# A change to a kernel

A Trainium2 kernel in Tile for eight cores. Each change is traced through the code before it is run; then its result is given, and at the end why.

## The inputs

From the reference program:

~~~python
kernel_name = 'mk_seq_preln_d2_jaxref_r8_7814f9'
~~~

The reference program's inputs, by name, type and shape, before any split over the cores:

~~~text
L0_attn_x: bfloat16 [8, 512, 128]
L0_attn_w: bfloat16 [384, 128]
L0_attn_w_out: bfloat16 [128, 128]
L0_ffn_router_w: bfloat16 [8, 128]
L0_ffn_w1: bfloat16 [8, 128, 512]
L0_ffn_b1: bfloat16 [8, 512]
L0_ffn_w2: bfloat16 [8, 512, 128]
L0_ffn_b2: bfloat16 [8, 128]
L1_attn_w_attn: bfloat16 [128, 144]
L1_attn_w_proj: bfloat16 [128, 128]
L1_ffn_w_freq_real: bfloat16 [128, 128]
L1_ffn_w_freq_imag: bfloat16 [128, 128]
L1_ffn_bias: bfloat16 [128]
~~~

## The kernel

This version passes the check below.

~~~python
import numpy as np
import ml_dtypes
import concourse.bass as bass
from concourse import mybir
F32 = mybir.dt.float32
BF = mybir.dt.bfloat16
ALU = mybir.AluOpType
ACT = mybir.ActivationFunctionType
AX = mybir.AxisListType
SCALE = float(1.0 / np.sqrt(8.0))
CAP = 129
def input_shard_spec():
    return {"L0_attn_x": (("core_a", "core_b", "hbm"), None, None)}
def _consts():
    n = 128
    i = np.arange(n)
    ident = np.eye(n)
    tri = (i[:, None] <= i[None, :]).astype(np.float64)
    ones = np.ones((n, n))
    blk = (i[:, None] // 8 == i[None, :] // 8).astype(np.float64)
    blk16 = (i[:, None] // 16 == i[None, :] // 16).astype(np.float64)
    ang = 2 * np.pi * ((i[:, None] * i[None, :]) % n) / n
    c, s = np.cos(ang), np.sin(ang)
    tri64 = np.zeros((n, n))
    tri64[:, :64] = (i[:, None] % 64 <= np.arange(64)[None, :])
    cen = np.eye(n) - 1.0 / n
    return np.concatenate([ident, tri, ones, blk, blk16, c, s, -s, tri64, cen], axis=1).astype(ml_dtypes.bfloat16)
def _fconsts():
    p = np.arange(128)
    hm = ((p[:, None] // 8) % 4 == np.arange(4)[None, :]).astype(np.float32)
    kk = ((p % 16) + 1).astype(np.float32)[:, None]
    iota9 = np.broadcast_to(np.arange(-1, 8, dtype=np.float32)[None, :], (128, 9))
    m16 = (np.arange(32)[None, :] // 16 == (p[:, None] % 32) // 16).astype(np.float32)
    selc = ((p[:, None] // 16 == np.arange(8)[None, :]) & (p[:, None] % 16 == 0)).astype(np.float32)
    mh = np.full((128, 4), -0.5, np.float32)
    return np.concatenate([hm, kk, selc, mh, np.eye(128, dtype=np.float32), np.ones((128, 128), np.float32), iota9, m16, -mh], axis=1).astype(np.float32)
def kernel(tc, ins, outs):
    nc = tc.nc
    out = outs[0]
    V, S, P, G = nc.vector, nc.scalar, nc.tensor, nc.gpsimd
    cdram = nc.inline_tensor(_consts(), name="cbf")
    fdram = nc.inline_tensor(_fconsts(), name="cf32")
    S.preload_act_table_set("natural_log_exp_and_others")
    with tc.sbuf_pool(name="c", bufs=1) as cp, tc.sbuf_pool(name="w", bufs=2) as wp, \
            tc.psum_pool(name="ps", bufs=1) as pp:
        xb = cp.tile([128, 4, 128], BF, name="xb")
        xv = ins["L0_attn_x"][:, :, :].rearrange("b (c p) d -> p (b c) d", p=128)
        nc.sync.dma_start(out=xb[:, 0:2, :], in_=xv[:, 0:2, :])
        nc.scalar.dma_start(out=xb[:, 2:4, :], in_=xv[:, 2:4, :])
        cs = cp.tile([128, 10 * 128], BF, name="cs")
        nc.sync.dma_start(out=cs[:], in_=cdram[:, :])
        w0 = cp.tile([128, 3, 128], BF, name="w0")
        nc.scalar.dma_start(out=w0[:], in_=ins["L0_attn_w"][:, :].rearrange("(k p) d -> p k d", p=128))
        cf = cp.tile([128, 318], F32, name="cf")
        nc.sync.dma_start(out=cf[:], in_=fdram[:, :])
        wout = cp.tile([128, 128], BF, name="wout")
        nc.sync.dma_start(out=wout[:], in_=ins["L0_attn_w_out"][:, :])
        rw = cp.tile([8, 128], BF, name="rw")
        nc.sync.dma_start(out=rw[:], in_=ins["L0_ffn_router_w"][:, :])
        W1r = [cp.tile([128, 4, 512], BF, name=f"w1r{g}") for g in range(2)]
        W1b = [cp.tile([128, 4, 512], BF, name=f"w1b{g}") for g in range(2)]
        W1 = [cp.tile([128, 4, 512], BF, name=f"w1_{g}") for g in range(2)]
        W2 = [cp.tile([128, 4, 4, 128], BF, name=f"w2_{g}") for g in range(2)]
        w1d = ins["L0_ffn_w1"]
        wat = cp.tile([128, 144], BF, name="wat")
        nc.sync.dma_start(out=wat[:], in_=ins["L1_attn_w_attn"][:, :])
        wpr = cp.tile([128, 128], BF, name="wpr")
        nc.sync.dma_start(out=wpr[:], in_=ins["L1_attn_w_proj"][:, :])
        wfr = cp.tile([128, 2, 128], BF, name="wfr")
        nc.sync.dma_start(out=wfr[:, 0, :], in_=ins["L1_ffn_w_freq_real"][:, :])
        nc.sync.dma_start(out=wfr[:, 1, :], in_=ins["L1_ffn_w_freq_imag"][:, :])
        fb = cp.tile([128, 128], BF, name="fb")
        nc.sync.dma_start(out=fb[:], in_=ins["L1_ffn_bias"].rearrange("(o d) -> o d", o=1).to_broadcast([128, 128]))
        for g in range(2):
            es = slice(4 * g, 4 * g + 4)
            nc.sync.dma_start(out=W1r[g][:], in_=w1d[es, :, :].rearrange("e d h -> d e h"))
            nc.sync.dma_start(out=W1b[g][:], in_=w1d[es, 127, :][None, :, :].to_broadcast([128, 4, 512]))
            nc.sync.dma_start(out=W1[g][127:128, :, :], in_=ins["L0_ffn_b1"][es, :][None, :, :])
        for g in range(2):
            es = slice(4 * g, 4 * g + 4)
            nc.sync.dma_start(out=W2[g][:], in_=ins["L0_ffn_w2"][es, :, :].rearrange("e (p k) d -> p e k d", k=4))
        b2 = cp.tile([32, 4, 128], BF, name="b2")
        G.memset(b2[:], 0.0)
        for c in range(4):
            nc.sync.dma_start(out=b2[8 * c:8 * c + 8, c, :], in_=ins["L0_ffn_b2"][:, :])
        ident, tri, ones, blk, blk16, Cc, Sc, Sn, tri64, cen = (cs[:, 128 * i:128 * i + 128] for i in range(10))
        tri64 = tri64[:, 0:64]
        hm = cf[:, 0:4]
        kk = cf[:, 4:5]
        selc = cf[:, 5:13]
        mh = cf[:, 13:17]
        idf = cf[:, 17:145]
        onesf = cf[:, 145:273]
        iota9 = cf[:, 273:282]
        m16 = cf[:, 282:314]
        ph = cf[:, 314:315]
        def mm(shape=(128, 512), dt=F32):
            return pp.tile(list(shape), dt, name="mm", tag="ch", bufs=3)
        def wt(shape=(128, 512)):
            return pp.tile(list(shape), F32, name="wt", tag="w", bufs=1)
        def unit(shape=(128, 2, 4, 128)):
            return pp.tile(list(shape), F32, name="u", tag="u", bufs=2)
        def sm(shape, dt=F32, name="t", bufs=4):
            return wp.tile(list(shape), dt, name=name, tag=name, bufs=bufs)
        xn1 = cp.tile([128, 4, 128], BF, name="xn1")
        xn2 = cp.tile([128, 4, 128], BF, name="xn2")
        G.memset(xn2[:, :, 127:128], 1.0)
        xnT = cp.tile([128, 4, 128], BF, name="xnT")
        kTx = cp.tile([128, 4, 128], BF, name="kTx")
        kTm = [cp.tile([128, 4, 128], BF, name=f"kTm{i}") for i in range(4)]
        Kt = cp.tile([128, 4, 128], BF, name="Kt")
        Vt = cp.tile([128, 4, 128], BF, name="Vt")
        qsT = cp.tile([128, 4, 128], BF, name="qsT")
        x1 = cp.tile([128, 4, 128], F32, name="x1")
        x2 = cp.tile([128, 4, 128], F32, name="x2")
        xn2T = cp.tile([128, 4, 128], BF, name="xn2T")
        sc = cp.tile([128, 4, 8], F32, name="sc")
        Va = cp.tile([128, 4, 9], BF, name="Va")
        G.memset(Va[:], 1.0)
        def stats(srcs):
            k = len(srcs)
            mv = sm([128, k, 2], name=f"mv{k}")
            for i, s in enumerate(srcs):
                st = sm([128, 6], name="st")
                V.bn_stats(out=st[:], in_=s)
                V.bn_aggr(out=mv[:, i, :], in_=st[:])
            return mv
        def ln(srcs, dsts, n=128, mv=None):
            k = len(srcs)
            mv = mv or stats(srcs)
            ve = sm([128, k], name=f"ve{k}")
            V.tensor_scalar(out=ve[:, :, None], in0=mv[:, :, 1:2], scalar1=1e-5, scalar2=None, op0=ALU.add)
            rs = sm([128, k], name=f"rs{k}")
            G.tensor_tensor(out=rs[:], in0=ve[:], in1=mh[:, 0:k], op=ALU.pow)
            for i, (s, d) in enumerate(zip(srcs, dsts or [])):
                V.tensor_scalar(out=d[:, 0:n], in0=s[:, 0:n], scalar1=mv[:, i, 0:1], scalar2=rs[:, i:i + 1], op0=ALU.subtract, op1=ALU.mult)
            return mv, ve, rs
        def transp(srcs, dst, eng):
            t = mm((128, 4, 128), BF)
            for i, s in enumerate(srcs):
                P.transpose(t[:, i, :], s, ident)
            (S.copy if eng is S else V.tensor_copy)(out=dst, in_=t[:, 0:len(srcs), :])
        wT = cp.tile([128, 3, 128], BF, name="wT")
        transp([w0[:, k, :] for k in range(3)], wT[:], S)
        rq = cp.tile([128, 4, 16], F32, name="rq")
        HF = [dict(hf=h, c2=slice(2 * h, 2 * h + 2), cc=[2 * h, 2 * h + 1]) for h in range(2)]
        def p1_ln(H):
            ln([xb[:, c, :] for c in H["cc"]], [xn1[:, c, :] for c in H["cc"]])
        def p1_proj(H):
            c2 = H["c2"]
            transp([xn1[:, c, :] for c in H["cc"]], xnT[:, c2, :], S)
            m = mm()
            P.matmul(m[:, 0:256], lhsT=wT[:, 1, :], rhs=xnT[:, c2, :].rearrange("p a b -> p (a b)"), start=True, stop=True)
            u = H["u"] = unit((128, 2, 512))
            for i, c in enumerate(H["cc"]):
                P.matmul(u[:, i, 0:384], lhsT=xnT[:, c, :], rhs=wT[:].rearrange("p a b -> p (a b)"), start=True, stop=True)
            S.activation(out=kTx[:, c2, :].rearrange("p a b -> p (a b)"), in_=m[:, 0:256], func=ACT.Exp, scale=SCALE)
        def p1_soft(H):
            c2, u = H["c2"], H["u"]
            ke = sm([128, 2, 128], BF, name="ke", bufs=2)
            S.activation(out=ke[:], in_=u[:, :, 128:256], func=ACT.Exp, scale=SCALE)
            q3 = u[:, :, 0:128].rearrange("p c (h l) -> p c h l", l=8)
            qm = sm([128, 2, 16], name="qm", bufs=2)
            V.tensor_reduce(out=qm[:], in_=q3, axis=AX.X, op=ALU.max)
            qe = H["qe"] = sm([128, 2, 16, 8], name="qe", bufs=2)
            V.tensor_tensor(out=qe[:], in0=q3, in1=qm[:, :, :, None].to_broadcast([128, 2, 16, 8]), op=ALU.subtract)
            V.tensor_scalar(out=Kt[:, c2, :], in0=ke[:], scalar1=1e-6, scalar2=None, op0=ALU.add)
            S.activation(out=qe[:], in_=qe[:], func=ACT.Exp, scale=SCALE)
            S.copy(out=Vt[:, c2, :], in_=u[:, :, 256:384])
        def p1_norm(H):
            c2, qe = H["c2"], H["qe"]
            kn = mm()
            for i, c in enumerate(H["cc"]):
                for c3 in range(c + 1):
                    P.matmul(kn[:, i * 128:(i + 1) * 128], lhsT=(tri if c3 == c else ones), rhs=Kt[:, c3, :], start=(c3 == 0), stop=(c3 == c))
            lk = H["lk"] = sm([128, 256], name="lk", bufs=2)
            S.activation(out=lk[:], in_=kn[:, 0:256], func=ACT.Ln)
            S.activation(out=lk[:], in_=lk[:], func=ACT.Exp, scale=-1.0)
            for i in range(4):
                V.tensor_scalar(out=kTm[i][:, c2, :], in0=kTx[:, c2, :], scalar1=1e-6, scalar2=hm[:, i:i + 1], op0=ALU.add, op1=ALU.mult)
            qs = sm([128, 2, 128], BF, name="qs", bufs=2)
            V.tensor_tensor(out=qs[:].rearrange("p a b -> p (a b)"), in0=qe[:].rearrange("p c h l -> p (c h l)"), in1=lk[:], op=ALU.mult)
            transp([qs[:, i, :] for i in range(2)], qsT[:, c2, :], S)
            qsum = sm([128, 2, 16], name="qsum", bufs=2)
            V.tensor_reduce(out=qsum[:], in_=qe[:], axis=AX.X, op=ALU.add)
            V.reciprocal(out=rq[:, c2, :], in_=qsum[:])
        for st in (p1_ln, p1_proj, p1_soft, p1_norm):
            for H in HF:
                st(H)
        lk = HF[1]["lk"]
        dum = cp.tile([1, 2], F32, name="dum")
        rwd = cp.tile([8, 128], F32, name="rwd")
        rwh = cp.tile([8, 2, 128], BF, name="rwh")
        rw127 = cp.tile([8, 1], F32, name="rw127")
        G.tensor_copy(out=rw127[:], in_=rw[:, 127:128])
        G.tensor_scalar(out=rwd[:], in0=rw[:], scalar1=rw127[:, 0:1], scalar2=None, op0=ALU.subtract)
        G.tensor_copy(out=rwh[:, 0, :], in_=rwd[:])
        G.tensor_tensor(out=rwh[:, 1, :], in0=rwd[:], in1=rwh[:, 0, :], op=ALU.subtract)
        t = mm((128, 4, 128), BF)
        rwT = cp.tile([128, 2, 8], BF, name="rwT")
        for i in range(2):
            P.transpose(t[:, i, 0:8], rwh[:, i, :], ident[0:8, 0:8])
        V.tensor_copy(out=rwT[:], in_=t[:, 0:2, 0:8])
        for e in range(8):
            G.tensor_tensor(out=W1[e // 4][0:127, e % 4, :], in0=W1r[e // 4][0:127, e % 4, :], in1=W1b[e // 4][0:127, e % 4, :], op=ALU.subtract)
        def l0_units(H):
            H["A"] = []
            for c in H["cc"]:
                A = wp.tile([128, 4, 4, 128], BF, name="A", tag="A", bufs=5)
                H["A"].append(A)
                for g in range(2):
                    u = unit()
                    for i in range(4):
                        for jj in range(2):
                            j = 2 * g + jj
                            P.matmul(u[:, jj, i, :], lhsT=kTm[i][32 * j:32 * j + 32, c, :], rhs=qsT[32 * j:32 * j + 32, c, :], start=True, stop=True)
                    uf = u[:].rearrange("p j i t -> p (j i) t")
                    af = A[:, 2 * g:2 * g + 2, :, :].rearrange("p j i t -> p (j i) t")
                    tm = tri[:, None, :].to_broadcast([128, 8, 128])
                    if g == 0 and c == H["cc"][0]:
                        V.tensor_tensor(out=af, in0=uf, in1=tm, op=ALU.mult)
                    else:
                        S.copy(out=af, in_=uf)
                        if H["hf"] == 0:
                            V.tensor_tensor(out=af, in0=af, in1=tm, op=ALU.mult)
                        else:
                            G.affine_select(out=af, in_=af, pattern=[[0, 8], [1, 128]], compare_op=ALU.is_ge, fill=0.0, base=0, channel_multiplier=-1)
        def l0_out(H):
            hf, c2 = H["hf"], H["c2"]
            st = wt((128, 4, 128))
            n0 = 0 if hf else 1
            for k in range(n0, 2):
                c = 2 * hf + k
                for c3 in range(c):
                    P.matmul(st[:, k, :], lhsT=Kt[:, c3, :], rhs=Vt[:, c3, :], start=(c3 == 0), stop=(c3 == c - 1))
            Sb = sm([128, 2, 128], BF, name="Sb", bufs=2)
            V.tensor_tensor(out=Sb[:, n0:, :], in0=st[:, n0:2, :], in1=blk[:, None, :].to_broadcast([128, 2 - n0, 128]), op=ALU.mult)
            y = wt((128, 2, 128))
            first = True
            for ci in range(2):
                c = 2 * hf + ci
                if ci >= n0:
                    P.matmul(y[:, ci, :], lhsT=qsT[:, c, :], rhs=Sb[:, ci, :], start=first, stop=False, skip_group_check=True)
                    first = False
                for h in range(16):
                    P.matmul(y[:, ci, 8 * h:8 * h + 8], lhsT=H["A"][ci][:, h // 4, h % 4, :], rhs=Vt[:, c, 8 * h:8 * h + 8], start=first, stop=(h == 15), skip_group_check=True)
                    first = False
            yb = sm([128, 2, 128], BF, name="yb2", bufs=2)
            V.tensor_tensor(out=yb[:].rearrange("p c (h l) -> p c h l", l=8), in0=y[:].rearrange("p c (h l) -> p c h l", l=8), in1=rq[:, c2, :, None].to_broadcast([128, 2, 16, 8]), op=ALU.mult)
            yT = sm([128, 2, 128], BF, name="yT2", bufs=2)
            transp([yb[:, 0, :], yb[:, 1, :]], yT[:], V if hf else S)
            m = mm((128, 2, 128))
            for ci in range(2):
                P.matmul(m[:, ci, :], lhsT=ident, rhs=xb[:, 2 * hf + ci, :], start=(ci == 0), stop=False, skip_group_check=True)
            for ci in range(2):
                P.matmul(m[:, ci, :], lhsT=yT[:, ci, :], rhs=wout[:], start=False, stop=True, skip_group_check=True)
            H["mv"] = stats([m[:, ci, :] for ci in range(2)])
            S.copy(out=x1[:, c2, :], in_=m[:])
        scr = cp.tile([128, 4, 8, 16], F32, name="scr")
        def router(H):
            hf, c2, cc_ = H['hf'], H['c2'], H['cc']
            ln([x1[:, c, :] for c in cc_], [xn2[:, c, :] for c in cc_], n=127, mv=H['mv'])
            transp([xn2[:, c, :] for c in cc_], xn2T[:, c2, :], V if hf else S)
        def router_b(H):
            hf, c2, cc_ = H['hf'], H['c2'], H['cc']
            m = mm()
            for i, c in enumerate(cc_):
                for k in range(2):
                    P.matmul(m[:, 8 * i:8 * i + 8], lhsT=xn2T[:, c, :], rhs=rwT[:, k, :], start=(k == 0), stop=(k == 1))
            lg = m[:, 0:16].rearrange("p (c e) -> p c e", e=8)
            rm = sm([128, 2], name="rm")
            V.tensor_reduce(out=rm[:], in_=lg, axis=AX.X, op=ALU.max)
            z = sm([128, 2, 8], name="z")
            V.tensor_tensor(out=z[:], in0=lg, in1=rm[:, :, None].to_broadcast([128, 2, 8]), op=ALU.subtract)
            S.activation(out=z[:], in_=z[:], func=ACT.Tanh, scale=0.5)
            dn = sm([128, 2, 8], name="dn")
            V.tensor_scalar(out=dn[:], in0=z[:], scalar1=-1.0, scalar2=1.0, op0=ALU.mult, op1=ALU.add)
            V.reciprocal(out=dn[:], in_=dn[:])
            V.scalar_tensor_tensor(out=z[:], in0=z[:], scalar=1.0, in1=dn[:], op0=ALU.add, op1=ALU.mult)
            V.tensor_reduce(out=rm[:], in_=z[:], axis=AX.X, op=ALU.add)
            V.reciprocal(out=rm[:], in_=rm[:])
            V.tensor_tensor(out=sc[:, c2, :], in0=z[:], in1=rm[:, :, None].to_broadcast([128, 2, 8]), op=ALU.mult)
            H['scr'] = V.tensor_copy(out=scr[:, c2, :, :], in_=sc[:, c2, :, None].to_broadcast([128, 2, 8, 16]))
        def router_c(H):
            hf, c2, cc_ = H['hf'], H['c2'], H['cc']
            for c in cc_:
                P.transpose(pT[:, c * 128:(c + 1) * 128], scr[:, c, :, :].rearrange("p e k -> p (e k)"), idf)
            with tc.issue_after(HF[1]['scr'].ins):
                V.tensor_copy(out=pr[:, hf * 256:hf * 256 + 256], in_=pT[:, hf * 256:hf * 256 + 256])
        wkr = cp.tile([128, 16, 8], BF, name="wkr")
        G.tensor_copy(out=wkr[:], in_=wat[:, None, 128:136].to_broadcast([128, 16, 8]))
        hmb = cp.tile([128, 4, 128], BF, name="hmb")
        G.tensor_copy(out=hmb[:], in_=hm[:, :, None].to_broadcast([128, 4, 128]))
        AT = cp.tile([128, 128], BF, name="AT")
        BT = cp.tile([128, 128], BF, name="BT")
        Mf = cp.tile([128, 128], BF, name="Mf")
        m = mm()
        P.matmul(m[:, 0:128], lhsT=wfr[:, 0, :], rhs=Cc, start=True, stop=False)
        P.matmul(m[:, 0:128], lhsT=wfr[:, 1, :], rhs=Sc, start=False, stop=True)
        S.mul(AT[:], m[:, 0:128], 1.0 / 128)
        m = mm()
        P.matmul(m[:, 0:128], lhsT=wfr[:, 1, :], rhs=Cc, start=True, stop=False)
        P.matmul(m[:, 0:128], lhsT=wfr[:, 0, :], rhs=Sn, start=False, stop=True)
        S.mul(BT[:], m[:, 0:128], 1.0 / 128)
        m = mm()
        P.matmul(m[:, 0:128], lhsT=AT[:], rhs=Cc, start=True, stop=False)
        P.matmul(m[:, 0:128], lhsT=BT[:], rhs=Sn, start=False, stop=True)
        S.copy(out=Mf[:], in_=m[:, 0:128])
        Mc = cp.tile([128, 128], BF, name="Mc")
        m = mm()
        P.matmul(m[:, 0:128], lhsT=cen, rhs=Mf[:], start=True, stop=True)
        S.copy(out=Mc[:], in_=m[:, 0:128])
        wpT = cp.tile([128, 1, 128], BF, name="wpT")
        transp([wpr[:]], wpT[:], S)
        WP = cp.tile([128, 2, 128], BF, name="WP")
        G.tensor_copy(out=WP[:, 0, :], in_=wpr[:])
        m = mm()
        P.matmul(m[:, 0:128], lhsT=wpT[:, 0, :], rhs=Mc[:], start=True, stop=True)
        S.copy(out=WP[:, 1, :], in_=m[:, 0:128])
        l0_units(HF[0])
        l0_out(HF[0])
        l0_units(HF[1])
        S.activation(out=dum[:, 0:1], in_=HF[1]['A'][1][0:1, 2, 0, 0:1], func=ACT.Gelu)
        l0_out(HF[1])
        pr = cp.tile([128, 512], F32, name="pr")
        pT = wt()
        hT = [[cp.tile([128, 4, 256], BF, name=f"hT{e}_{hf}") for hf in range(2)] for e in range(8)]
        def gelu(hf, pre={}, post={}):
            xr = xn2T[:, 2 * hf:2 * hf + 2, :].rearrange("p a b -> p (a b)")
            for e in range(8):
                for f in pre.get(e, []):
                    f()
                u = unit((128, 4, 256))
                w1e = W1[e // 4][:, e % 4, :].rearrange("d (p k) -> d k p", k=4)
                for k in range(4):
                    P.matmul(u[:, k, :], lhsT=w1e[:, k, :], rhs=xr, start=True, stop=True)
                S.activation(out=hT[e][hf][:], in_=u[:], func=ACT.Gelu)
                for f in post.get(e, []):
                    f()
        tk = pT
        CH = [None] * 4
        def moe_mm(c, gs=(0, 1), lazy=False):
            us = [(mm if c == 0 or (c, g) in ((1, 0), (2, 0)) else wt)((128, 4, 128))[:] if g in gs else None for g in range(2)]
            def one(g, e, k):
                P.matmul(us[g][:, e, :], lhsT=hT[4 * g + e][c // 2][:, k, (c % 2) * 128:(c % 2) * 128 + 128], rhs=W2[g][:, e, k, :], start=(k == 0), stop=(k == 3))
            todo = [(g, e, k) for g in gs for e in range(4) for k in range(4)]
            if lazy:
                return us, [lambda a=a: one(*a) for a in todo]
            for a in todo:
                one(*a)
            return us
        us0, q0 = [None, None], None
        def fill0(g):
            u_, q = moe_mm(0, (g,), lazy=True)
            us0[g] = u_[g]
            return q
        qa = [lambda a=a: P.matmul(us0[0][:, a // 4, :], lhsT=hT[a // 4][0][:, a % 4, 0:128], rhs=W2[0][:, a // 4, a % 4, :], start=(a % 4 == 0), stop=(a % 4 == 3)) for a in range(16)]
        qa.insert(0, lambda: fill0(0))
        H0, H1 = HF
        with tc.manual_schedule(engines={mybir.EngineType.PE}):
            router(H0)
            router_b(H0)
            gelu(0, {}, {1: [lambda: router(H1)], 2: [lambda: router_b(H1)], 4: [lambda: router_c(H0)],
                         5: qa[0:5], 6: qa[5:9] + [lambda: router_c(H1)], 7: qa[9:17]})
        junk = cp.tile([128, 512], F32, name="junk")
        junk2 = cp.tile([128, 512], F32, name="junk2")
        thf = cp.tile([128, 1], F32, name="thf")
        def c1(name):
            return cp.tile([128, 1], F32, name=name)
        def count(th):
            cnt = sm([128, 1], name="cnt")
            V.tensor_scalar(out=junk[:], in0=pr[:], scalar1=th[:, 0:1], scalar2=None, op0=ALU.is_ge, op1=ALU.add, accum_out=cnt[:])
            cT = sm([128, 32], name="cT")
            V.transpose(out=cT[:], in_=cnt[:, 0:1].to_broadcast([128, 32]))
            cM = sm([128, 32], name="cM")
            n = sm([128, 1], name="n")
            V.scalar_tensor_tensor(out=cM[:], in0=cT[:], scalar=CAP - 0.5, in1=m16, op0=ALU.is_ge, op1=ALU.mult, accum_out=n[:])
            return cT, n
        def axpy(out, a, x, y):
            V.scalar_tensor_tensor(out=out[:], in0=x, scalar=a, in1=y, op0=ALU.mult, op1=ALU.add)
            return out
        with tc.issue_after(HF[1]['scr'].ins):
            mvp = stats([pr[:, 0:256]])
        sg, wa, wb, lo0, th1, b2_, lo1, th2, b3_, hi = (c1(f"q{i}") for i in range(10))
        G.tensor_tensor(out=sg[:], in0=mvp[:, 0, 1:2], in1=ph, op=ALU.pow)
        V.tensor_scalar(out=wa[:], in0=sg[:], scalar1=2.0 / 17.0, scalar2=None, op0=ALU.mult)
        axpy(lo0, -0.33, sg[:], mvp[:, 0, 0:1])
        axpy(th1, wa[:, 0:1], kk, lo0[:])
        G.tensor_scalar(out=wb[:], in0=wa[:], scalar1=1.0 / 16.0, scalar2=None, op0=ALU.mult)
        axpy(b2_, wb[:, 0:1], kk, lo0[:])
        _, n1 = count(th1)
        axpy(th2, wa[:, 0:1], n1[:], b2_[:])
        axpy(lo1, wa[:, 0:1], n1[:], lo0[:])
        V.tensor_tensor(out=b3_[:], in0=lo1[:], in1=wb[:], op=ALU.add)
        cT, n2 = count(th2)
        axpy(hi, wb[:, 0:1], n2[:], b3_[:])
        jk = V.scalar_tensor_tensor(out=junk[:], in0=pr[:], scalar=hi[:, 0:1], in1=pr[:], op0=ALU.is_lt, op1=ALU.mult)
        cl = sm([128, 32], name="cl")
        G.tensor_scalar(out=cl[:], in0=cT[:], scalar1=CAP - 0.5, scalar2=None, op0=ALU.is_lt)
        G.tensor_tensor(out=cl[:], in0=cl[:], in1=m16, op=ALU.mult)
        G.tensor_tensor(out=cl[:], in0=cl[:], in1=cT[:], op=ALU.mult)
        cnh = sm([128, 8], name="cnh")
        with tc.issue_after(jk.ins):
            V.max(out=cnh[:], in_=cl[:])
        m8 = sm([128, 8], name="m8")
        V.max(out=m8[:], in_=junk[:])
        oh9 = sm([128, 9], name="oh9")
        G.tensor_scalar(out=oh9[:], in0=iota9, scalar1=cnh[:, 0:1], scalar2=CAP - 1.0, op0=ALU.add, op1=ALU.is_equal)
        oh = sm([128, 8], name="oh")
        G.tensor_tensor(out=oh[:], in0=oh9[:, 0:8], in1=oh9[:, 1:9], op=ALU.add)
        oh2 = sm([128, 8], name="oh2")
        V.scalar_tensor_tensor(out=oh2[:], in0=oh[:], scalar=0.5, in1=m8[:], op0=ALU.mult, op1=ALU.mult, accum_out=thf[:])
        thD = sm([128, 8], name="thD")
        V.tensor_scalar(out=thD[:], in0=selc, scalar1=thf[:, 0:1], scalar2=None, op0=ALU.mult)
        m = tk[:, 64:72]
        gates = cp.tile([128, 4, 8], F32, name="gates")
        gatb = cp.tile([128, 4, 8], BF, name="gatb")
        msk = cp.tile([128, 4, 8], F32, name="msk")
        gTb = cp.tile([32, 128], BF, name="gTb")
        def moe_gT(ps):
            P.transpose(ps, gatb[:].rearrange("p c e -> p (c e)"), ident)
            V.tensor_copy(out=gTb[:], in_=ps)
        TB = [None] * 4
        slow = [False]
        def moe_gate(c, us, gs=(0, 1)):
            if TB[c] is None:
                TB[c] = sm([128, 8, 128], BF, name="tb", bufs=3)
            tb = TB[c]
            for g in gs:
                if g == 0 and c == 2 and not slow[0]:
                    for e in range(4):
                        S.activation(out=tb[:, e, :], in_=us[g][:, e, :], func=ACT.Copy, scale=gates[:, c, e:e + 1])
                else:
                    V.tensor_tensor(out=tb[:, 4 * g:4 * g + 4, :], in0=us[g], in1=gates[:, c, 4 * g:4 * g + 4, None].to_broadcast([128, 4, 128]), op=ALU.mult)
        def moe_acc(c):
            ch = CH[c] = pp.tile([128, 512], F32, name="ch", tag="ch", bufs=3)
            P.matmul(ch[:, 0:128], lhsT=gTb[:], rhs=b2[:, c, :], start=True, stop=False, skip_group_check=True)
            for e in range(8):
                P.matmul(ch[:, 0:128], lhsT=ident, rhs=TB[c][:, e, :], start=False, stop=(e == 7), skip_group_check=True)
            V.tensor_tensor(out=x2[:, c, :], in0=ch[:, 0:128], in1=x1[:, c, :], op=ALU.add)
            LN3[c] = ln([x2[:, c, :]], [xn3[:, c, :]])
        LN3 = [None] * 4
        late = [None]
        xn3 = cp.tile([128, 4, 128], BF, name="xn3")
        xn3T = cp.tile([128, 4, 128], BF, name="xn3T")
        q1T = cp.tile([128, 4, 128], BF, name="q1T")
        k1m = cp.tile([128, 4, 4, 128], BF, name="k1m")
        wid = [128, 128, 128, 130]
        og = [cp.tile([128, wid[c]], BF, name=f"og{c}") for c in range(4)]
        every = [cp.tile([128, 8, wid[c]], BF, name=f"every{c}") for c in range(4)]
        G.memset(og[3][:, 128:130], 0.0)
        fs = cp.tile([128, 5], F32, name="fs")
        xM = cp.tile([128, 4, 128], F32, name="xM")
        def prep_T(c):
            xT = CH[c][:].bitcast(BF)[:, 800:928]
            P.transpose(xT, xn3[:, c, :], ident)
            V.tensor_copy(out=xn3T[:, c, :], in_=xT)
        def prep_qk(c):
            ch = CH[c]
            mv, ve, rs = LN3[c]
            P.matmul(ch[:, 0:128], lhsT=wkr[:].rearrange("p a b -> p (a b)"), rhs=xn3T[:, c, :], start=True, stop=True, skip_group_check=True)
            P.matmul(ch[:, 144:272], lhsT=wat[:, 0:128], rhs=xn3T[:, c, :], start=True, stop=True, skip_group_check=True)
            P.matmul(ch[:, 480:488], lhsT=xn3T[:, c, :], rhs=wat[:, 136:144], start=True, stop=True, skip_group_check=True)
            P.matmul(ch[:, 272:400], lhsT=xn3T[:, c, :], rhs=Mc[:], start=True, stop=True, skip_group_check=True)
            kr = sm([128, 128], BF, name="kr", bufs=2)
            V.tensor_copy(out=kr[:], in_=ch[:, 0:128])
            S.copy(out=q1T[:, c, :], in_=ch[:, 144:272])
            late[0] = V.tensor_tensor(out=k1m[:, c, :, :], in0=hmb[:], in1=kr[:, None, :].to_broadcast([128, 4, 128]), op=ALU.mult)
            V.tensor_copy(out=Va[:, c, 0:8], in_=ch[:, 480:488])
            sd = sm([128, 1], name="sd")
            G.tensor_tensor(out=sd[:], in0=ve[:], in1=rs[:], op=ALU.mult)
            S.activation(out=xM[:, c, :], in_=ch[:, 272:400], func=ACT.Copy, scale=sd[:, 0:1])
        U = [(c, sb, g) for c in range(4) for sb in [c] + list(range(c)) for g in range(2)]
        N = len(U)
        PT = [None] * N
        def score(n, shift=None):
            c, sb, g = U[n]
            u = unit()
            for i in range(4):
                for jj in range(2):
                    j = 2 * g + jj
                    P.matmul(u[:, jj, i, :], lhsT=k1m[32 * j:32 * j + 32, sb, i, :], rhs=q1T[32 * j:32 * j + 32, c, :], start=True, stop=shift is None, skip_group_check=shift is not None)
                    if shift:
                        P.matmul(u[:, jj, i, :], lhsT=shift[0][:, 4 * j + i, :], rhs=shift[1][:], start=False, stop=True, skip_group_check=True)
            Pt = PT[n] = wp.tile([128, 8, 128], BF, name="Pt", tag="Pt", bufs=8)
            S.activation(out=Pt[:], in_=u[:].rearrange("p j i t -> p (j i) t"), func=ACT.Exp, scale=SCALE)
            if sb == c:
                if g == 0 or shift:
                    G.affine_select(out=Pt[:], in_=Pt[:], pattern=[[0, 8], [1, 128]], compare_op=ALU.is_ge, fill=0.0, base=0, channel_multiplier=-1)
                else:
                    V.tensor_tensor(out=Pt[:], in0=Pt[:], in1=tri[:, None, :].to_broadcast([128, 8, 128]), op=ALU.mult)
        def av(n):
            c, sb, g = U[n]
            first = n == U.index((c, c, 0))
            last = n + 1 == N or U[n + 1][0] != c
            for k in range(8):
                h = 8 * g + k
                P.matmul(CH[c][:, 9 * h:9 * h + 9], lhsT=PT[n][:, k, :], rhs=Va[:, sb, :], start=first and k == 0, stop=last, skip_group_check=True)
            if last:
                y9 = CH[c][:, 0:144].rearrange("p (h n) -> p h n", n=9)
                rd = sm([128, 16], name="rd")
                V.reciprocal(out=rd[:, :, None], in_=y9[:, :, 8:9])
                j16 = sm([128, 16], name="j16")
                V.scalar_tensor_tensor(out=j16[:, :, None], in0=rd[:, :, None], scalar=1.0, in1=y9[:, :, 8:9], op0=ALU.mult, op1=ALU.max, accum_out=fs[:, c:c + 1])
                yb = YB[c] = sm([128, 128], BF, name="yb", bufs=2)
                V.tensor_tensor(out=yb[:].rearrange("p (h l) -> p h l", l=8), in0=y9[:, :, 0:8], in1=rd[:, :, None].to_broadcast([128, 16, 8]), op=ALU.mult)
        YB, YT = [None] * 4, [None] * 4
        def tail_T(c):
            yT = YT[c] = sm([128, 128], BF, name="yT", bufs=2)
            yTp = CH[c][:].bitcast(BF)[:, 800:928]
            P.transpose(yTp, YB[c][:], ident)
            V.tensor_copy(out=yT[:], in_=yTp)
        def tail_P(c, og=og):
            m = CH[c][:, 144:400]
            P.matmul(m, lhsT=YT[c][:], rhs=WP[:].rearrange("p a b -> p (a b)"), start=True, stop=True, skip_group_check=True)
            x3 = sm([128, 128], name="x3", bufs=2)
            V.tensor_tensor(out=x3[:], in0=m[:, 0:128], in1=x2[:, c, :], op=ALU.add)
            mv, ve, rs = ln([x3[:]], None)
            x3b = sm([128, 128], name="x3b", bufs=2)
            G.tensor_tensor(out=x3b[:], in0=x3[:], in1=fb[:], op=ALU.add)
            z = sm([128, 128], name="z4", bufs=2)
            V.tensor_tensor(out=z[:], in0=m[:, 128:256], in1=xM[:, c, :], op=ALU.add)
            V.scalar_tensor_tensor(out=og[c][:, 0:128], in0=z[:], scalar=rs[:, 0:1], in1=x3b[:], op0=ALU.mult, op1=ALU.add)
        ov = out[:, :, :].rearrange("b (c p) d -> c p b d", p=128)
        with tc.collective(replica_groups=[list(range(8))], shared_outs=[t[:] for t in every], sems=4) as cc:
            def send(c):
                cc.remote_dma_broadcast_einops(every[c][:], og[c][:], remote_sem=cc.sems[c], repeat="R p f -> S p R f")
            def recv(c):
                cc.wait_inc(cc.sems[c], 16, acquire=[every[c][:]])
                nc.sync.dma_start(out=ov[c, :, 0:4, :], in_=every[c][:, 0:4, 0:128])
                (nc.scalar if c == 3 else nc.sync).dma_start(out=ov[c, :, 4:8, :], in_=every[c][:, 4:8, 0:128])
            def run(todo):
                for f in todo:
                    f()
            def flag_topk():
                nsel = sm([128, 1], name="cnt")
                with tc.issue_after(late[0].ins):
                    V.tensor_scalar(out=junk[:], in0=pr[:], scalar1=thf[:, 0:1], scalar2=None, op0=ALU.is_ge, op1=ALU.add, accum_out=nsel[:])
                V.tensor_scalar(out=fs[:, 4:5], in0=nsel[:], scalar1=float(CAP), scalar2=1e36, op0=ALU.not_equal, op1=ALU.mult)
            def flag_out():
                with nc.allow_low_precision("a flag"):
                    V.tensor_reduce(out=og[3][:, 128:129], in_=fs[:], axis=AX.X, op=ALU.add)
            with tc.manual_schedule(engines={mybir.EngineType.PE}):
                q0 = fill0(1)
                us1, q1 = moe_mm(1, (0,), lazy=True)
                fill = q0 + q1
                def thresh():
                    P.matmul(m, lhsT=onesf, rhs=thD[:], start=True, stop=True)
                    V.tensor_tensor(out=msk[:], in0=sc[:], in1=m[:, None, :].to_broadcast([128, 4, 8]), op=ALU.is_ge)
                    V.tensor_tensor(out=gates[:], in0=sc[:], in1=msk[:], op=ALU.mult)
                    G.tensor_copy(out=gatb[:], in_=gates[:])
                def gT0():
                    moe_gT(tk[:].bitcast(BF)[0:32, 512:640])
                    moe_gate(0, us0)
                def w1b():
                    u1_, q1b = moe_mm(1, (1,), lazy=True)
                    us1[1] = u1_[1]
                    run(q1b)
                    moe_gate(1, us1)
                post = {e: fill[6 * e:6 * e + 6] for e in range(5)}
                post[5] = fill[30:]
                post[6] = [gT0]
                post[7] = [w1b, lambda: moe_acc(0)]
                gelu(1, {6: [thresh]}, post)
                S.activation(out=dum[:, 1:2], in_=hT[7][1][0:1, 0, 0:1], func=ACT.Exp)
                us2, us3 = [None, None], [None, None]
                def w23(c, us, g):
                    u_, q = moe_mm(c, (g,), lazy=True)
                    us[g] = u_[g]
                    return q
                run(w23(2, us2, 0))
                moe_gate(2, us2, (0,))
                moe_acc(1)
                q = w23(2, us2, 1)
                prep_T(0)
                run(q[:8])
                prep_qk(0)
                prep_T(1)
                run(q[8:])
                score(0)
                prep_qk(1)
                moe_gate(2, us2, (1,))
                score(1)
                def w3(g):
                    run(w23(3, us3, g))
                    moe_gate(3, us3, (g,))
                X = {0: [lambda: moe_acc(2)],
                     1: [lambda: w3(0)],
                     2: [lambda: av(0), lambda: av(1), lambda: prep_T(2)],
                     3: [lambda: prep_qk(2), lambda: w3(1)],
                     4: [lambda: tail_T(0), lambda: av(2), lambda: av(4)],
                     5: [lambda: av(3), lambda: tail_P(0), lambda: send(0), lambda: av(5)],
                     6: [lambda: moe_acc(3)],
                     7: [lambda: tail_T(1), lambda: prep_T(3)],
                     8: [lambda: av(6), lambda: av(8), lambda: tail_P(1), lambda: send(1), lambda: prep_qk(3)],
                     9: [lambda: av(7), lambda: av(9), flag_topk],
                     12: [lambda: tail_T(2)],
                     13: [lambda: tail_P(2), lambda: send(2)],
                     14: [lambda: av(12), lambda: av(14)],
                     15: [lambda: av(13), lambda: av(15)],
                     19: [lambda: av(19), lambda: tail_T(3), flag_out, lambda: tail_P(3), lambda: send(3), lambda: recv(0), lambda: recv(1), lambda: recv(2), lambda: recv(3)]}
                for n in (10, 11, 16, 17, 18):
                    X[n] = [lambda n=n: av(n)]
                for n in range(N):
                    if n + 2 < N:
                        score(n + 2)
                    run(X[n])
        m = mm((128, 8))
        P.matmul(m[0:1, :], lhsT=ones[:, 0:1], rhs=every[3][:, :, 128], start=True, stop=True)
        ok8 = cp.tile([1, 8], F32, name="ok8")
        okn = cp.tile([1, 1], F32, name="okn")
        V.tensor_scalar(out=ok8[:], in0=m[0:1, :], scalar1=1e30, scalar2=None, op0=ALU.is_lt, op1=ALU.add, accum_out=okn[:])
        safe = nc.values_load(okn[:].bitcast(mybir.dt.int32))
        def redo():
            slow[0] = True
            V.tensor_copy(out=junk[:], in_=pr[:])
            for r in range(17):
                m8 = sm([128, 8], name="m8")
                V.max(out=m8[:], in_=junk[:])
                if r == 16:
                    V.memset(m8[:, 1:8], -1.0)
                V.match_replace(out=junk[:], in_to_replace=m8[:], in_values=junk[:], imm_value=-2.0)
            V.tensor_tensor(out=junk2[:], in0=junk[:], in1=pr[:], op=ALU.not_equal)
            t = unit((128, 4, 128))
            for c in range(4):
                P.transpose(t[:, c, :], junk2[:, c * 128:(c + 1) * 128], idf)
            V.tensor_copy(out=msk[:], in_=t[:].rearrange("p c (e k) -> p c e k", k=16)[:, :, :, 0])
            V.tensor_tensor(out=gates[:], in0=sc[:], in1=msk[:], op=ALU.mult)
            G.tensor_copy(out=gatb[:], in_=gates[:])
            t = wt()
            moe_gT(t[:].bitcast(BF)[0:32, 0:128])
            neg = cp.tile([128, 128], BF, name="neg")
            G.memset(neg[:], 0.0)
            G.affine_select(out=neg[:], in_=neg[:], pattern=[[-1, 128]], compare_op=ALU.is_ge, fill=-1e30, base=0, channel_multiplier=1)
            sel = cp.tile([128, 16, 128], BF, name="sel")
            G.tensor_copy(out=sel[:], in_=ident[:, 0:16, None].to_broadcast([128, 16, 128]))
            og2 = [cp.tile([128, 128], BF, name=f"og2{c}") for c in range(4)]
            for c in range(4):
                u = unit((128, 8, 128))
                us = [u[:, 0:4, :], u[:, 4:8, :]]
                for e in range(8):
                    for k in range(4):
                        P.matmul(u[:, e, :], lhsT=hT[e][c // 2][:, k, (c % 2) * 128:(c % 2) * 128 + 128], rhs=W2[e // 4][:, e % 4, k, :], start=(k == 0), stop=(k == 3))
                TB[c] = None
                moe_gate(c, us)
                moe_acc(c)
                prep_T(c)
                prep_qk(c)
                mx = sm([128, 16], name="mx")
                nk = (c + 1) * 128
                for h in range(0, 16, 2):
                    j = h // 4
                    u = unit((128, 2, 512))
                    for s in range(2):
                        P.matmul(u[:, s, 0:nk].rearrange("p (a b) -> p a b", b=128), lhsT=q1T[32 * j:32 * j + 32, c, :], rhs=k1m[32 * j:32 * j + 32, 0:c + 1, h % 4 + s, :], start=True, stop=False, skip_group_check=True)
                        P.matmul(u[:, s, nk - 128:nk], lhsT=ident, rhs=neg[:], start=False, stop=True, skip_group_check=True)
                    V.tensor_reduce(out=mx[:, h:h + 2], in_=u[:, :, 0:nk], axis=AX.X, op=ALU.max)
                nm = sm([128, 128], BF, name="nm", bufs=2)
                V.memset(nm[:, 16:128], 0.0)
                V.tensor_scalar(out=nm[:, 0:16], in0=mx[:], scalar1=-1.0, scalar2=None, op0=ALU.mult)
                t = wt((128, 128))
                nt = t[:].bitcast(BF)[:, 0:128]
                P.transpose(nt, nm[:], ident)
                nmT = sm([128, 128], BF, name="nmT", bufs=2)
                V.tensor_copy(out=nmT[:], in_=nt)
                for n in range(N):
                    if U[n][0] == c:
                        score(n, (sel, nmT))
                        av(n)
                tail_T(c)
                tail_P(c, og2)
            with tc.collective(replica_groups=[list(range(8))], shared_outs=[t[:, :, 0:128] for t in every], sems=1) as cc:
                for c in range(4):
                    cc.remote_dma_broadcast_einops(every[c][:, :, 0:128], og2[c][:], remote_sem=cc.sems[0], repeat="R p f -> S p R f")
                cc.wait_inc(cc.sems[0], 64, acquire=[t[:, :, 0:128] for t in every])
            for c in range(4):
                nc.sync.dma_start(out=ov[c, :, :, :], in_=every[c][:, :, 0:128])
        with tc.If(safe != 0x41000000, preferred_fallthrough_block=False):
            redo()
~~~

## The check

Each version is built for the chip and then run in the instruction-level simulator with its race detector on. The run must end, and the outputs must be finite and agree with the reference within bounds. A version can fail by a data race, a semaphore race, a deadlock, NaN or inf, wrong values, a read of memory that it has not written, or a refusal by the build. The simulator fills memory that was never written with NaN and refuses most reads of bytes that still belong to an earlier tile. Tile gives a tile its slot at its first write; tiles of one tag take their slots in the order in which the code first writes them, while other ready work may be reordered; a deadlock over slots is found when the kernel is built. The race detector takes semaphore waits and drains, with what follows from them, as order. Queue order serves between TensorE's matmuls and transposes, except in the row-tile case below; on another engine it does not order a compute instruction's write after an earlier compute instruction's read, whatever the distance. It also counts as data races, when nothing orders them, two engines on one PSUM bank and 32-partition quadrant, reads included; two matmuls from different row tiles of one tiling mode into one bank and quadrant; and two Pool instructions in which different Q7 cores both read or both write the same 16 partitions, the cores being counted from each operand's start partition. A wait on an engine's compute instruction covers its earlier compute instructions. Most reads of SBUF or PSUM bytes last written under another tensor's name are refused, padding included.

## Change 1, to the kernel above

~~~diff
--- before.py
+++ after.py
@@ -286,7 +286,7 @@
             for c in cc_:
                 P.transpose(pT[:, c * 128:(c + 1) * 128], scr[:, c, :, :].rearrange("p e k -> p (e k)"), idf)
             with tc.issue_after(HF[1]['scr'].ins):
-                V.tensor_copy(out=pr[:, hf * 256:hf * 256 + 256], in_=pT[:, hf * 256:hf * 256 + 256])
+                H['pr'] = V.tensor_copy(out=pr[:, hf * 256:hf * 256 + 256], in_=pT[:, hf * 256:hf * 256 + 256])
         wkr = cp.tile([128, 16, 8], BF, name="wkr")
         G.tensor_copy(out=wkr[:], in_=wat[:, None, 128:136].to_broadcast([128, 16, 8]))
         hmb = cp.tile([128, 4, 128], BF, name="hmb")
@@ -385,7 +385,8 @@
         G.tensor_tensor(out=sg[:], in0=mvp[:, 0, 1:2], in1=ph, op=ALU.pow)
         V.tensor_scalar(out=wa[:], in0=sg[:], scalar1=2.0 / 17.0, scalar2=None, op0=ALU.mult)
         axpy(lo0, -0.33, sg[:], mvp[:, 0, 0:1])
-        axpy(th1, wa[:, 0:1], kk, lo0[:])
+        with tc.issue_after(HF[1]['pr'].ins):
+            axpy(th1, wa[:, 0:1], kk, lo0[:])
         G.tensor_scalar(out=wb[:], in0=wa[:], scalar1=1.0 / 16.0, scalar2=None, op0=ALU.mult)
         axpy(b2_, wb[:, 0:1], kk, lo0[:])
         _, n1 = count(th1)
@@ -433,7 +434,7 @@
                 else:
                     V.tensor_tensor(out=tb[:, 4 * g:4 * g + 4, :], in0=us[g], in1=gates[:, c, 4 * g:4 * g + 4, None].to_broadcast([128, 4, 128]), op=ALU.mult)
         def moe_acc(c):
-            ch = CH[c] = pp.tile([128, 512], F32, name="ch", tag="ch", bufs=3)
+            ch = CH[c] = wt() if c == 3 and not slow[0] else pp.tile([128, 512], F32, name="ch", tag="ch", bufs=3)
             P.matmul(ch[:, 0:128], lhsT=gTb[:], rhs=b2[:, c, :], start=True, stop=False, skip_group_check=True)
             for e in range(8):
                 P.matmul(ch[:, 0:128], lhsT=ident, rhs=TB[c][:, e, :], start=False, stop=(e == 7), skip_group_check=True)
@@ -525,7 +526,6 @@
         with tc.collective(replica_groups=[list(range(8))], shared_outs=[t[:] for t in every], sems=4) as cc:
             def send(c):
                 cc.remote_dma_broadcast_einops(every[c][:], og[c][:], remote_sem=cc.sems[c], repeat="R p f -> S p R f")
-            def recv(c):
                 cc.wait_inc(cc.sems[c], 16, acquire=[every[c][:]])
                 nc.sync.dma_start(out=ov[c, :, 0:4, :], in_=every[c][:, 0:4, 0:128])
                 (nc.scalar if c == 3 else nc.sync).dma_start(out=ov[c, :, 4:8, :], in_=every[c][:, 4:8, 0:128])
@@ -555,12 +555,14 @@
                 def w1b():
                     u1_, q1b = moe_mm(1, (1,), lazy=True)
                     us1[1] = u1_[1]
-                    run(q1b)
+                    run(q1b[:6])
+                    moe_acc(0)
+                    run(q1b[6:])
                     moe_gate(1, us1)
                 post = {e: fill[6 * e:6 * e + 6] for e in range(5)}
                 post[5] = fill[30:]
                 post[6] = [gT0]
-                post[7] = [w1b, lambda: moe_acc(0)]
+                post[7] = [w1b]
                 gelu(1, {6: [thresh]}, post)
                 S.activation(out=dum[:, 1:2], in_=hT[7][1][0:1, 0, 0:1], func=ACT.Exp)
                 us2, us3 = [None, None], [None, None]
@@ -568,16 +570,19 @@
                     u_, q = moe_mm(c, (g,), lazy=True)
                     us[g] = u_[g]
                     return q
-                run(w23(2, us2, 0))
+                q = w23(2, us2, 0)
+                run(q[:4])
+                moe_acc(1)
+                run(q[4:])
                 moe_gate(2, us2, (0,))
-                moe_acc(1)
                 q = w23(2, us2, 1)
                 prep_T(0)
-                run(q[:8])
+                run(q[:5])
                 prep_qk(0)
+                run(q[5:12])
+                score(0)
                 prep_T(1)
-                run(q[8:])
-                score(0)
+                run(q[12:])
                 prep_qk(1)
                 moe_gate(2, us2, (1,))
                 score(1)
@@ -589,8 +594,8 @@
                      2: [lambda: av(0), lambda: av(1), lambda: prep_T(2)],
                      3: [lambda: prep_qk(2), lambda: w3(1)],
                      4: [lambda: tail_T(0), lambda: av(2), lambda: av(4)],
-                     5: [lambda: av(3), lambda: tail_P(0), lambda: send(0), lambda: av(5)],
-                     6: [lambda: moe_acc(3)],
+                     5: [lambda: moe_acc(3), lambda: av(3), lambda: tail_P(0), lambda: send(0), lambda: av(5)],
+                     6: [],
                      7: [lambda: tail_T(1), lambda: prep_T(3)],
                      8: [lambda: av(6), lambda: av(8), lambda: tail_P(1), lambda: send(1), lambda: prep_qk(3)],
                      9: [lambda: av(7), lambda: av(9), flag_topk],
@@ -598,7 +603,7 @@
                      13: [lambda: tail_P(2), lambda: send(2)],
                      14: [lambda: av(12), lambda: av(14)],
                      15: [lambda: av(13), lambda: av(15)],
-                     19: [lambda: av(19), lambda: tail_T(3), flag_out, lambda: tail_P(3), lambda: send(3), lambda: recv(0), lambda: recv(1), lambda: recv(2), lambda: recv(3)]}
+                     19: [lambda: av(19), lambda: tail_T(3), flag_out, lambda: tail_P(3), lambda: send(3)]}
                 for n in (10, 11, 16, 17, 18):
                     X[n] = [lambda n=n: av(n)]
                 for n in range(N):
~~~

### Trace

1. The hunks in order.
 - `router_c` stores the handle of the copy into `pr` as `H['pr']`; no buffer changes.
 - `axpy(th1, ...)` moves under `tc.issue_after(HF[1]['pr'].ins)`, adding a VectorE order edge.
 - `moe_acc` takes `CH[3]` from `wt()` (tag "w", bufs=1) instead of tag "ch" (bufs=3), outside the redo.
 - `def recv(c)` disappears, so its `wait_inc` and two output DMAs become the tail of `send(c)`; sems[0..3] and `every[c]`.
 - `w1b` runs six of `q1b`, then `moe_acc(0)`, then the rest; `post[7]` loses its second entry.
 - `moe_acc(1)` moves to after four matmuls of (2,0); (2,1) is cut 5/7/4 around `prep_qk(0)`, `score(0)`, `prep_T(1)`.
 - `moe_acc(3)` moves from trip 6 to the start of trip 5.
 - Trip 19 loses its four `recv` calls.

2. The new edge. Is `HF[1]['pr']` set before it is read? `router_c(H1)` runs in `gelu(0)`'s `post[6]`, ahead of the `th1` line. `axpy` issues `V.scalar_tensor_tensor`, and the stored handle is a VectorE copy, the same kind of object as `H['scr']`. Can the edge close a cycle? That copy waits on transposes of `scr[1]`, hence on the routers, none of which needs `th1`. `count(th1)` reads the whole of `pr` anyway, so the edge adds little.

3. PSUM space. Tags: "ch" 3 banks, "w" 1, "u" 2 tiles of 4 KiB, or 4 banks: 8 in all. `CH[3]` from `wt()` is [128,512] F32, 2 KiB, one bank. The total is unchanged.

4. First writes of tag "w" in the main part: `pT` (also `tk`, `m`, the bf16 view in `gT0`), (1,1), (2,1), (3,0), (3,1), `CH[3]`. In `moe_mm` the mm list is `c == 0 or (c, g) in ((1, 0), (2, 0))`, which confirms both (3,g) go to `wt`. For each, check that its predecessor's readers are traced earlier.
 - (1,1) follows `gT0`, which reads `tk` last.
 - (2,1) follows `moe_gate(1, us1)` at the end of `w1b`.
 - (3,0), trip 1, follows `moe_gate(2, us2, (1,))`.
 - (3,1), trip 3, follows the gate in `w3(0)`.
 - `CH[3]`, trip 5, follows the gate in `w3(1)` at trip 3.
 Does anything ask for "w" while `CH[3]` lives, from trip 5 to `tail_P(3)` in trip 19? No `wt` or `moe_mm` call occurs in trips 5 to 19. The next is in `redo`, after `tail_P(3)`, and there `slow[0]` is True so `CH[3]` goes back to "ch". The slot sequence has no cycle.

5. First writes of tag "ch": (0,0), (0,1), (1,0), CH0, (2,0), CH1, CH2, then `m = mm((128, 8))`. CH0 is now written inside `w1b`, when (0,0), (0,1) and (1,0) hold three slots. Is (0,0) released without anything after CH0? Its reader is `moe_gate(0, us0)` in `gT0`, traced in `post[6]`; that closes it. (2,0) takes (0,1)'s slot, with the same reader. CH1, after four matmuls of (2,0), needs (1,0), read by `moe_gate(1, us1)`. CH2 at trip 0 needs (2,0), read by `moe_gate(2, us2, (0,))`, which comes before. The final `m` finds CH0 free after `tail_P(0)`.

6. Do the interleaved groups spoil accumulation? `q1b[:6]` covers e=0 k=0..3 and e=1 k=0,1, leaving e=1 open in the "w" bank. `moe_acc(0)` then starts its own group in a "ch" bank. The Trainium skill's PSUM page says a first matmul clears bits only in its own bank and quadrants, so e=1's partial sum survives. `q[:4]` stops at a group end. `q[:5]` leaves e=1 open after k=0 and `q[5:12]` ends e=2; between them `prep_qk(0)` writes CH0's bank. `score(0)` writes the "u" banks. The open groups are therefore untouched. `score` sends row tile j to `u[:, jj, ...]`, where each jj is 2 KiB, so two row tiles never share a bank within a unit.

7. Data for the early calls. `moe_acc(0)` reads `gTb` and `TB[0]`, both written by `gT0`. `moe_acc(1)` reads `TB[1]`, complete after `w1b`. `score(0)` reads `k1m` and `q1T` of chunk 0 from `prep_qk(0)` before it; it needs nothing of chunk 1. `moe_acc(3)` reads `TB[3]`, both halves gated by trip 3. TB has bufs=3: `TB[3]`, first written at trip 1, reuses `TB[0]`, whose reader `moe_acc(0)` is earlier.

8. Rings `ve1` and `rs1`, bufs=4. New order: acc0, acc1, acc2, acc3, tailP0, tailP1, tailP2, tailP3. `prep_qk(3)` in trip 8 reads acc3's tiles; is their slot wanted sooner? tailP0 reuses acc0 and tailP1 reuses acc1, both read by `prep_qk(0)` and `(1)`; acc2 was read in trip 3 and tailP2 comes in trip 13. acc3's slot is asked for only by tailP3. `mv1` has `mvp` in front, which shifts it by one: acc3 is fifth and takes `mvp`'s slot, whose readers are the early threshold lines. Nothing still needed is overtaken.

9. `CH[3]` inside attention. `prep_T(3)` at trip 7 follows `moe_acc(3)` at trip 5, `prep_qk(3)` is trip 8, and av(12) is first at trip 14 with start on k=0 only. The bank layout (0:272, 272:400, 400:464 as bf16 800:928, 480:488) fits the 512 columns exactly as it does in a "ch" tile. Pt order: score(8) at trip 6 needs PT[0], read by av(0) at trip 2, unchanged.

10. The waits moved into `send(c)`. Could core A wait for chunk 0 while core B needs something from A to send chunk 0? Each `send(c)` broadcasts before its `wait_inc(cc.sems[c], 16, ...)`. All eight cores run this code, and chunk 0's sends precede every wait; chunk 1's sends may stand behind wait 0, which all chunk-0 sends satisfy; likewise up to 3. By induction no cycle arises, even if one engine issues both. Which engine takes the wait is not in the printed lines. Each chunk has its own semaphore and buffer, so no other increment can meet the wait, and the count is still 16.

11. Do the output DMAs stay behind the arrival? They read `every[c]`, the tensor named in `acquire`, after the wait, as the moved lines are in the same order. Later remote writes of this collective go to other `every` tensors. The flag matmul reads `every[3][:, :, 128]` after `send(3)`'s wait; the redo's second collective acquires `every` later again. `flag_out` and `tail_P(3)` still precede `send(3)`, so `og[3]` is whole.

12. Weighing: no hunk leaves a read ahead of its write or a slot asked for by something its holder depends on. The riskiest new access is `CH[3]` in the single "w" slot, closed by `w3(1)`'s gate at trip 3 and by the absence of any later `wt()` before `redo`. Second is the early wait amid compute, closed by the send preceding it on every core; the unseen placement of that wait leaves some doubt. The forecast is a pass.

Verdict before the run: it passes the check (chance of passing: 83 in 100).

### Result

The version passed the check.

## Why change 1 passed

A near version deadlocked:

~~~text
concourse.bass_interp.DeadlockException: Deadlock detected!
Tile u_2665 (needed by I-2666, InstMatmult from kernel.py::483) is waiting for a slot of tag 'u' (without tag= or offset=, a tile's tag is its name) of pool 'ps' (bufs=2); all of that tag's slots are held by u_2609, u_2637.
Tile wt_2605 (needed by I-2606, InstMatmult from kernel.py::668) is waiting for a slot of tag 'w' of pool 'ps' (bufs=1); all of that tag's slots are held by wt_2519.
If the tiles on a line above must be live at the same time, raise bufs= for their tag or give some of them another tag.
[cut]
~~~

From that version to this one:

~~~diff
--- before.py
+++ after.py
@@ -435,5 +435,5 @@
                     V.tensor_tensor(out=tb[:, 4 * g:4 * g + 4, :], in0=us[g], in1=gates[:, c, 4 * g:4 * g + 4, None].to_broadcast([128, 4, 128]), op=ALU.mult)
         def moe_acc(c):
-            ch = CH[c] = wt() if c == 3 else pp.tile([128, 512], F32, name="ch", tag="ch", bufs=3)
+            ch = CH[c] = wt() if c == 3 and not slow[0] else pp.tile([128, 512], F32, name="ch", tag="ch", bufs=3)
             P.matmul(ch[:, 0:128], lhsT=gTb[:], rhs=b2[:, c, :], start=True, stop=False, skip_group_check=True)
             for e in range(8):
~~~

The clause `and not slow[0]` keeps this version buildable. Tag "w" has one slot. In the main part `wt()` can serve `CH[3]`, because after `w3(1)` nothing else asks for "w" until `redo`, which follows `tail_P(3)`. Inside `redo` the loop does ask again: `t = wt((128, 128))`, for `nt`, comes after `moe_acc(c)` and before the scores. `redo` sets `slow[0] = True` first, so there `CH[3]` takes tag "ch", and "w" is free.

The near version had only `wt() if c == 3`. In `redo` at c = 3, `CH[3]` then held "w" until `tail_P`. `nt` waited for that slot; `nmT` is copied from `nt`; the shift matmul of `score(n, (sel, nmT))` needs `nmT`; `av` and `tail_P`, the last users of `CH[3]`, need the scores. The message fits: `wt_2605` waits on `wt_2519`, likely `nt` on `CH[3]`. `u_2665` waits behind `u_2609` and `u_2637`, likely score tiles whose first matmuls were placed before the shift. `redo` is built whether or not it runs, so the build finds the cycle and no program results. The rule is a slot requested by something its holder's release depends on: the requests, the tags and the holders come from the message, the dependence from the code.

On a chip. No chip run of this version is shown, and a pass in the simulator leaves that open.

The trace in hindsight. The forecast was right. Step 4 decided it: "there `slow[0]` is True so `CH[3]` goes back to "ch"" is the line that matters, though the step does not follow `t = wt((128, 128))` in the `redo` loop, which shows why it is needed. Step 10 is false in "chunk 1's sends may stand behind wait 0": by default `wait_inc` executes nothing and holds no engine; later accesses of `every[c]` on this core wait. Its question of which engine takes the wait rested on unprinted lines, and step 12's "early wait amid compute" carries the same mistake. The pass settles that doubt for the simulator. The lists in steps 4 and 5 are not complete for the main part: `st` and `y` of `l0_out` take "w" before `pT`, and earlier `mm()` tiles take "ch" before (0,0); the change moves none of them, so the conclusions hold. The other slot orders, the rings and the matmul splits stand.

To carry over. When a helper that is also called from a fallback path moves a long-lived tile to a one-slot tag, list every request for that tag on both paths between the tile's first write and its last reader.
